# A change to a kernel

A Trainium2 kernel in raw Bass. Each change is traced through the code before it is run; then its result is given, and at the end why.

## The inputs

From the reference program:

~~~python
kernel_name = 'mk_decoder_preln_d1_seqx_r4_fae1e5'
~~~

The reference program's inputs, by name, type and shape:

~~~text
x: float32 [2, 1024, 256]
ctx_768: float32 [2, 154, 192]
L0_attn_Wq: float32 [256, 256]
L0_attn_bq: float32 [256]
L0_attn_Wk: float32 [256, 256]
L0_attn_bk: float32 [256]
L0_attn_Wv: float32 [256, 256]
L0_attn_bv: float32 [256]
L0_attn_Wo: float32 [256, 256]
L0_attn_bo: float32 [256]
L0_xattn_w_q: float32 [256, 1024]
L0_xattn_w_k: float32 [192, 1024]
L0_xattn_w_v: float32 [192, 1024]
L0_xattn_w_o: float32 [1024, 256]
L0_xattn_b_o: float32 [256]
L0_ffn_w_router: float32 [16, 256]
L0_ffn_gate_up_proj: float32 [16, 256, 1024]
L0_ffn_down_proj: float32 [16, 512, 256]
L0_ffn_w_gate: float32 [512, 256]
L0_ffn_w_up: float32 [512, 256]
L0_ffn_w_down: float32 [256, 512]
~~~

## The kernel

This version passes the check below. Parts that the changes do not touch are left out, as marked.

~~~python
from contextlib import ExitStack
import numpy as np
import concourse.bass as bass
from concourse import mybir
F32 = mybir.dt.float32
BF16 = mybir.dt.bfloat16
U32 = mybir.dt.uint32
I32 = mybir.dt.int32
ALU = mybir.AluOpType
ACT = mybir.ActivationFunctionType
AX = mybir.AxisListType
P = 128
B, S, C = 2, 1024, 256
CB = 4
CT = CB * P
NCH = B * S // CT
FC = C // P
NBLK = B * S // P
EPS = 1e-5
NEG = -1.0e30
H, HD = 16, 16
GH = 4
NG = B * H // GH
VW = 32
SELF_SCALE = HD ** -0.5
Q_PART = (0, 0, 0, 1, 1, 2)
K_PART = (0, 1, 2, 0, 1, 0)
NPROD = len(Q_PART)
RUNS = ((0, 3), (3, 2), (5, 1))
KROWS = NPROD * HD
KROWS_M = KROWS + 3
QB = S // P
STEPS = [(qc, kb) for qc in range(S // CT) for kb in [*range(qc * CB, (qc + 1) * CB), *range(qc * CB)]]
NST = len(STEPS)
UNITS = [(h, qb) for h in range(GH) for qb in (0,1,2,3,4,5,6,7)]
NU = len(UNITS)
UNITS_AT = {2: 4, 3: 4, 4: 4, 5: 4, 6: 4, 7: 4, 8: 4, 9: 4}
UNIT_STEPS = list(UNITS_AT)
assert sum(UNITS_AT.values()) == NU
SPLIT_STEP = UNIT_STEPS[-1] + 1
TURN_STEP = (CB + 1, 1)
TURNS = NU + 3
P_SLOTS, S_SLOTS = 8, 3
XH, XD = 16, 64
SK, CD = 154, 192
CK = CD // 2
PAIRS = XH // 2
PK = 2 * SK
KC = 103
NKC = 3
XI = XH * XD
XSCALE = XD ** -0.5
XU = PAIRS * CB
T_LAG, PV_LAG = 3, 5
E, F = 16, 512
FF = F // P
WS = 4
NT = 32
def bcast_rows(v):
    return v.rearrange("(o n) -> o n", o=1).to_broadcast((P, v.shape[0]))
def build(nc, x, ctxT, wq, bq, wk, bk, wv, bv, wo, bo, wqx, wkx, wvx, wox, box, wr, wgu, wdn, wsg, wsu, wsd, out):
    parts_d = nc.dram_tensor("qk_parts", (3, 2, B, C, S), BF16, kind="Internal").ap()
    vx_d = nc.dram_tensor("cross_values", (B, SK, XI), F32, kind="Internal").ap()
    xg_d = nc.dram_tensor("expert_rows_in", (NT * P, C), F32, kind="Internal").ap()
    yg_d = nc.dram_tensor("expert_rows_out", (NT * P, C), F32, kind="Internal").ap()
    with ExitStack() as ctx:
        def sb(name, shape, dt=F32, where=ctx):
            return where.enter_context(nc.sbuf_tensor(name, shape, dt))
        def sem(name):
            return ctx.enter_context(nc.semaphore(name))
        x_all = sb("x_all", [P, NBLK, C])
        ident = sb("ident", [P, P])
        identb = sb("identb", [P, P], BF16)
        maskq = sb("maskq", [P, P], BF16)
        maskk = sb("maskk", [P, P], BF16)
        before = sb("before", [P, P], BF16)
        onesb = sb("onesb", [P, P], BF16)
        xn_all = sb("xn_all", [P, NBLK, C])
        stats = sb("stats", [P, CB, 6])
        mv = sb("mv", [P, CB, 2])
# ... lines 81 to 87 left out
        wr_s = sb("wr_s", [P, FC, E])
        zeros = sb("zeros", [P, C])
        with ExitStack() as attn:
            y_tok = sb("y_tok", [P, NG // 2, QB, 2 * GH * HD], F32, attn)
# ... lines 92 to 128 left out
                xnT_all = sb("xnT_all", [P, FC, B * S], F32, late)
                wsg_s = sb("wsg_s", [P, FC, F], F32, late)
                wsu_s = sb("wsu_s", [P, FC, F], F32, late)
                wsd_s = sb("wsd_s", [P, FF, C], F32, late)
        with ExitStack() as moe:
            sgl = sb("sgl", [P, CT], F32, moe)
            shT = sb("shT", [P, FF, CT], F32, moe)
            lg_all = sb("lg_all", [P, NBLK, E], F32, moe)
            mx = sb("mx", [P, NBLK], F32, moe)
            emx = sb("emx", [P, NBLK], F32, moe)
            score = sb("score", [P, NBLK], F32, moe)
            em99 = sb("em99", [P, E], F32, moe)
            cand = sb("cand", [P, NBLK, E], F32, moe)
            pick = sb("pick", [P, NBLK], F32, moe)
            onehot = sb("onehot", [P, NBLK, E], F32, moe)
            onehotb = sb("onehotb", [P, NBLK, E], BF16, moe)
            steps128 = sb("steps128", [P, NBLK], F32, moe)
            over = sb("over", [P, E, NBLK], F32, moe)
            tiles = sb("tiles", [P, E], F32, moe)
            ones_e = sb("ones_e", [P, E], F32, moe)
            ends = sb("ends", [P, E], F32, moe)
            base_t = sb("base", [P, E], F32, moe)
            posf = sb("posf", [P, NBLK], F32, moe)
            pos = sb("pos", [P, NBLK], U32, moe)
            tno = sb("tno", [1, NT], F32, moe)
            passed = sb("passed", [1, NT, E], F32, moe)
            eotf = sb("eotf", [1, NT], F32, moe)
            eot = sb("eot", [1, NT], I32, moe)
            act_s = [sb(f"act{s}", [P, FF, P], F32, moe) for s in range(2)]
            hT = [sb(f"hT{s}", [P, FF, P], F32, moe) for s in range(2)]
            yo = [sb(f"yo{s}", [P, C], F32, moe) for s in range(2)]
            xgT = [sb(f"xgT{s}", [P, FC, P], F32, moe) for s in range(2)]
            xg = [sb(f"xg{s}", [P, C], F32, moe) for s in range(WS)]
            wgu_s = [sb(f"wgu{s}", [P, FC, 2 * F], F32, moe) for s in range(WS)]
            wdn_s = [sb(f"wdn{s}", [P, FF, C], F32, moe) for s in range(WS)]
        ps = ctx.enter_context(nc.psum_tensor("ps", [P, 8, 512], F32))
        passed_wait = {e: sem(f"passed_{e}") for e in ("dve", "pool", "pe")}
        def wait_apart(eng, name, which, value):
            eng.wait_ge(which, value)
            eng.sem_inc(passed_wait[name], 1)
        class Use:
            def __init__(self, n, slot):
                self.n, self.slot = n, slot
        def use_before(j):
            return Use(j, j % 2)
        def units_of(k):
            first = sum(n for kk, n in UNITS_AT.items() if kk < k)
            return range(first, first + UNITS_AT[k])
        def use_of(g, s, what, u=0, last=False):
            before_out = units_of(TURN_STEP[0])[-1] + 1
            j = {"unit": u + (u >= before_out), "out0": before_out, "max": NU + 1, "out1": NU + 2}[what]
            if last:
                j = {"out0": 0, "out1": 1}[what]
            return Use(g * TURNS + (NU + 1 + j), (NU + 1 + s * TURNS + j) % 2)
        MT_ALL = NU + 1 + (NG - 1) * TURNS + 2 + 2
        class Chain:
            def __init__(self, eng, name):
                self.eng, self.sem, self.base, self.n = eng, sem(name), 0, 0
            def add(self, ins):
                ins.then_inc(self.sem, 1)
                self.n += 1
            def wait(self):
                self.eng.wait_ge(self.sem, self.base + self.n)
            def wait_apart(self, name):
                wait_apart(self.eng, name, self.sem, self.base + self.n)
            def turn(self, i, per):
                self.start, self.per = self.base + self.n, per
                self.base, self.n = i * per + self.start, 0
            def turned(self, turns):
                assert self.n == self.per, (self.n, self.per)
                self.base, self.n = self.start + turns * self.per, 0
# ... lines 200 to 202 left out
        in_cross, in_shared = sem("in_cross"), sem("in_shared")
        zero_rows = sem("zero_rows")
        kx_ready, kx_act, kx_dve = sem("kx_ready"), sem("kx_act"), sem("kx_dve")
        vc_ready, vc_act, vc_dve, vc_out = sem("vc_ready"), sem("vc_act"), sem("vc_dve"), sem("vc_out")
        var_ready, rstd_ready, xn_ready = sem("var_ready"), sem("rstd_ready"), sem("xn_ready")
        t1_ready, xnT_ready = sem("t1_ready"), sem("xnT_ready")
        qk_ready, qk_taken, hi_ready, v_ready, v_taken = sem("qk_ready"), sem("qk_taken"), sem("hi_ready"), sem("v_ready"), sem("v_taken")
        qf_free, mid_ready, lo_ready = sem("qf_free"), sem("mid_ready"), sem("lo_ready")
        hi_out, mid_out, lo_out = sem("hi_out"), sem("mid_out"), sem("lo_out")
        bo_added = sem("bo_added")
        q_in = [sem(f"stack_in{s}") for s in range(2)]
        vp_ready = [sem(f"vp_ready{s}") for s in range(2)]
        shift_in = [sem(f"shift_in{s}") for s in range(2)]
        m_ready, m_taken = sem("m_ready"), sem("m_taken")
        shift_ready = sem("shift_ready")
        s_ready, p_ready, pv_done, o_copied = sem("s_ready"), sem("p_ready"), sem("pv_done"), sem("o_copied")
        ty_ready, yT_ready, wo_done, xn2_ready, box_added = sem("ty_ready"), sem("yT_ready"), sem("wo_done"), sem("xn2_ready"), sem("box_added")
        t2_ready, xnT2_ready = sem("t2_ready"), sem("xnT2_ready")
        vx_free, vx_in = sem("vx_free"), sem("vx_in")
        t3_ready, xnT3_ready = sem("t3_ready"), sem("xnT3_ready")
        var2_ready, rstd2_ready = sem("var2_ready"), sem("rstd2_ready")
        qx_ready, qx_taken = sem("qx_ready"), sem("qx_taken")
        sx_ready, mx_ready, ex_ready, px_ready = sem("sx_ready"), sem("mx_ready"), sem("ex_ready"), sem("px_ready")
        tx_ready, tx_act, tx_dve = sem("tx_ready"), sem("tx_act"), sem("tx_dve")
        ox_ready, ox_act, ox_dve = sem("ox_ready"), sem("ox_act"), sem("ox_dve")
        wox_done, x2_ready, xn3_ready, lg_ready = sem("wox_done"), sem("x2_ready"), sem("xn3_ready"), sem("lg_ready")
        mxl_ready, exp_ready, oh_ready, rank_ready, tno_ready = sem("mxl_ready"), sem("exp_ready"), sem("oh_ready"), sem("rank_ready"), sem("tno_ready")
        xs_ready, pos_ready, eot_ready, scattered = sem("xs_ready"), sem("pos_ready"), sem("eot_ready"), sem("scattered")
        gs_ready, us_ready, gs_silu, hs_ready, us_taken, ds_ready, ds_taken = (sem(n) for n in ("gs_ready", "us_ready", "gs_silu", "hs_ready", "us_taken", "ds_ready", "ds_taken"))
        w_in = [sem(f"w_in{s}") for s in range(WS)]
        xg_in = [sem(f"xg_in{s}") for s in range(WS)]
        te_ready, xgT_ready, ge_ready, ue_ready, silu_ready, he_ready, de_ready, yo_ready = (sem(n) for n in ("te_ready", "xgT_ready", "ge_ready", "ue_ready", "silu_ready", "he_ready", "de_ready", "yo_ready"))
        yo_out = [sem(f"yo_out{s}") for s in range(2)]
        gathered = [sem(f"gathered{n}") for n in range(4)]
        out_ready, stored = sem("out_ready"), sem("stored")
        block = ctx.enter_context(nc.Block())
        @block.sync
        def _(sp):
            def rows(w):
                return w.rearrange("(t p) n -> p t n", p=P)
            def load_context_and_weights():
                sp.dma_start(ctx_s[:], ctxT.rearrange("(t p) n -> p t n", p=CK)).then_inc(in_ctx, 16)
                sp.dma_start(wkx_s[:], wkx.rearrange("(t p) n -> p t n", p=CK)).then_inc(in_ctx, 16)
                sp.dma_start(wvx_s[:], wvx.rearrange("(t p) n -> p t n", p=CK)).then_inc(in_ctx, 16)
                sp.dma_start(x_all[:], x.rearrange("b (k p) c -> p (b k) c", p=P)).then_inc(in_x, 16)
                for n, w in enumerate((wq, wk, wv)):
                    sp.dma_start(wqkv[:, :, n, :], rows(w)).then_inc(in_qkv, 16)
                for n, b_ in enumerate((bq, bk)):
                    sp.dma_start(bqk[:, 2 * n:2 * n + 2], b_.rearrange("(t p) -> p t", p=P), allow_slow_non_contiguous=True).then_inc(in_qkv, 16)
                sp.dma_start(bv_s[:], bcast_rows(bv)).then_inc(in_qkv, 16)
                sp.dma_start(bo_s[:], bcast_rows(bo)).then_inc(in_rest, 16)
                sp.dma_start(box_s[:], bcast_rows(box)).then_inc(in_rest, 16)
                sp.dma_start(wo_s[:], rows(wo)).then_inc(in_rest, 16)
                sp.dma_start(wr_s[:], rows(wr)).then_inc(in_rest, 16)
                sp.wait_ge(ready_zero, 1)
                for t in range(NT):
                    sp.dma_start(xg_d[t * P:(t + 1) * P, :], zeros[:]).then_inc(zero_rows, 16)
            def store_parts(b, cc):
                c = b * 2 + cc
                for j, (ready, done) in enumerate(((hi_ready, hi_out), (mid_ready, mid_out), (lo_ready, lo_out))):
                    for qk in range(2):
                        dst = parts_d[j, qk, bass.ds(b, 1), :, bass.ds(cc * CT, CT)].rearrange("o (m p) t -> p (o m) t", p=P)
                        if qk == 0:
                            sp.wait_ge(ready, c + 1)
                        sp.dma_start(dst, qp[:, j, 2 * qk:2 * qk + 2, :]).then_inc(done, 16)
            def load_stacks(g, s):
                for part, st, qk in ((Q_PART, qst, 0), (K_PART, kst, 1)):
                    for j, n in RUNS:
                        if qk == 0:
                            src = parts_d[part[j]:part[j] + 1, qk].to_broadcast((n, B, C, S))
                        else:
                            src = parts_d[part[j]:part[j] + n, qk]
                        src = src.rearrange("a b (g d h) t -> a (b g) d (h t)", h=GH, d=HD)[:, bass.ds(g, 1)]
                        sp.dma_start(st[s][HD * j:HD * (j + n), :, :].rearrange("p h t -> p (h t)"),
                                     src.rearrange("a o d n -> a (o d) n")).then_inc(q_in[s], 16)
            def load_shift(g, s):
                sp.wait_ge(shift_ready, g + 1)
                for j in range(3):
                    sp.dma_start(qst[s][KROWS + j:KROWS + j + 1, :, :].rearrange("o h (b q) -> o (h b) q", q=P),
                                 nmp[:, j, :]).then_inc(shift_in[s], 16)
            load_context_and_weights()
            sp.wait_ge(vc_act, 4)
            sp.wait_ge(vc_dve, 4)
            sp.dma_start(vx_d.rearrange("b (k p) n -> p b k n", p=SK // 2), vtmp[:]).then_inc(vc_out, 16)
            sp.sem_inc(hi_out, 32)
            sp.sem_inc(mid_out, 32)
# ... lines 289 to 313 left out
            sp.wait_ge(vc_out, 16)
            with sp.Fori(0, B) as b:
                sp.wait_ge(vx_free, b + 1)
                src = vx_d[bass.ds(b, 1)].rearrange("o k (m h d) -> (o k) m h d", m=PAIRS, h=2)
                r = 2 * KC - SK
                for rows_, c, h, k0 in (((0, KC), 0, 0, 0), ((0, SK - KC), 1, 0, KC), ((SK - KC, KC), 1, 1, 0),
                                        ((0, SK - r), 2, 1, r)):
                    n = rows_[1] - rows_[0]
                    sp.dma_start(vx[rows_[0]:rows_[1], :, c, XD * h:XD * h + XD], src[k0:k0 + n, :, h, :]).then_inc(vx_in, 16)
                del r
            sp.wait_ge(eot_ready, 1)
            sp.wait_ge(scattered, 16 * NBLK)
            def load_tile(t, s):
                e = sp.value_load(eot[0:1, bass.ds(t, 1)], min_val=0, max_val=E - 1)
                row = sp.snap(t)
                sp.dma_start(xg[s][:], xg_d.rearrange("(t p) c -> t p c", p=P)[bass.ds(row, 1)].rearrange("o p c -> (o p) c")).then_inc(xg_in[s], 16)
                sp.dma_start(wgu_s[s][:], wgu[bass.ds(e, 1)].rearrange("o (t p) n -> p (o t) n", p=P)).then_inc(w_in[s], 16)
                sp.dma_start(wdn_s[s][:], wdn[bass.ds(e, 1)].rearrange("o (t p) n -> p (o t) n", p=P)).then_inc(w_in[s], 16)
            for s in range(WS):
                load_tile(s, s)
            with sp.Fori(1, NT // WS) as i:
                for s in range(WS):
                    sp.wait_ge(de_ready, i * WS + (s + 1 - WS))
                    load_tile(i * WS + s, s)
            for n in range(4):
                sp.wait_ge(out_ready, n + 1)
                sp.dma_start(out.rearrange("b (k p) c -> p (b k) c", p=P)[:, 4 * n:4 * n + 4, :], x_all[:, 4 * n:4 * n + 4, :]).then_inc(stored, 16)
            sp.wait_ge(stored, 64)
        @block.gpsimd
        def _(pool):
            chain = Chain(pool, "pool_chain")
            def do(ins):
                chain.add(ins)
                chain.wait()
            def tri(t, op, fill, base=0):
                return pool.affine_select(out=t[:], in_=t[:], compare_op=op, fill=fill, base=base,
                                          pattern=[[-1, P]], channel_multiplier=1)
            def powers(ready, done, turn):
                wait_apart(pool, "pool", ready, turn + 1)
                do(pool.tensor_scalar(vpe[:], mv[:, :, 1], EPS, None, ALU.add))
                pool.tensor_tensor(rstd[:], vpe[:], mhalf[:], ALU.pow).then_inc(done, 1)
            do(pool.memset(zeros[:], 0.0))
            pool.sem_inc(ready_zero, 1)
            do(pool.memset(ident[:], 0.0))
            do(tri(ident, ALU.not_equal, 1.0))
            do(pool.memset(identb[:], 0.0))
            do(tri(identb, ALU.not_equal, 1.0))
            pool.sem_inc(ready_const, 1)
            do(pool.memset(kx[:], 0.0))
            pool.sem_inc(ready_zero, 1)
            do(pool.memset(mhalf[:], -0.5))
            with pool.Fori(0, NCH) as c:
                chain.turn(c, 1)
                powers(var_ready, rstd_ready, c)
            chain.turned(NCH)
            do(pool.memset(maskq[:], 0.0))
            do(tri(maskq, ALU.is_ge, NEG))
            do(pool.memset(maskk[:], NEG))
            do(tri(maskk, ALU.is_gt, 0.0))
            do(pool.memset(before[:], 0.0))
            do(tri(before, ALU.is_ge, 1.0))
# ... lines 375 to 384 left out
            for k in range(NBLK):
                ins = pool.tensor_tensor(x_all[:, k, :], x_all[:, k, :], bo_s[:], ALU.add)
                chain.add(ins)
            chain.wait()
            pool.sem_inc(bo_added, 1)
            def copy_values(g, s):
                src = v_all[:].rearrange("p b g k n -> p (b g) k n")[:, bass.ds(g, 1)].rearrange("p o k (h d) -> p (o k) h d", h=GH)
                pool.tensor_copy(vp[s][:, :, :, 0:HD], src).then_inc(vp_ready[s], 1)
            pool.wait_ge(v_taken, NCH + 1)
            copy_values(0, 0)
            copy_values(1, 1)
            with pool.Fori(1, NG // 2) as i:
                for s in range(2):
                    pool.wait_ge(pv_done, i * (2 * NST) + ((s - 1) * NST + 2))
                    copy_values(i * 2 + s, s)
            pool.wait_ge(o_copied, 2 * NG + 1)
            do(pool.memset(px[:], 0.0))
            pool.sem_inc(vx_free, 1)
            for c in range(NCH):
                powers(var2_ready, rstd2_ready, c)
                pool.wait_ge(xn2_ready, c + 1)
                for k in range(c * CB, c * CB + CB):
                    chain.add(pool.tensor_tensor(x_all[:, k, :], x_all[:, k, :], box_s[:], ALU.add))
                chain.wait()
                pool.sem_inc(box_added, 1)
            with pool.Fori(0, NCH) as c:
                chain.turn(c, 1)
                powers(var2_ready, rstd2_ready, c + NCH)
            chain.turned(NCH)
            pool.wait_ge(ox_act, NCH * PAIRS // 2)
            pool.wait_ge(ox_dve, NCH * PAIRS // 2)
            do(pool.iota(em99[:], [[1, E]], base=-99, channel_multiplier=0, allow_small_or_imprecise_dtypes=True))
            do(pool.iota(steps128[:], [[P, NBLK]], base=0, channel_multiplier=0, allow_small_or_imprecise_dtypes=True))
            do(pool.iota(tno[:], [[1, NT]], base=0, channel_multiplier=0, allow_small_or_imprecise_dtypes=True))
            do(pool.memset(ones_e[:], 1.0))
            pool.sem_inc(tno_ready, 1)
            pool.wait_ge(zero_rows, 16 * NT)
            pool.wait_ge(pos_ready, 1)
            for k in range(NBLK):
                pool.wait_ge(xs_ready, k + 1)
                pool.indirect_dma_start(out=xg_d, out_offset=bass.IndirectOffsetOnAxis(ap=pos[:, k:k + 1], axis=0),
                                        in_=xn_all[:, k, :], in_offset=None).then_inc(scattered, 16)
            pool.wait_ge(scattered, 16 * NBLK)
            for s in range(2):
                pool.wait_ge(yo_out[s], 16 * (NT // 2 + 1))
            for k in range(NBLK):
                pool.indirect_dma_start(out=xn_all[:, k, :], out_offset=None, in_=yg_d,
                                        in_offset=bass.IndirectOffsetOnAxis(ap=pos[:, k:k + 1], axis=0)).then_inc(gathered[k // 4], 16)
        @block.scalar
        def _(act):
            act.sem_inc(p_ready, S_SLOTS)
            act.sem_inc(qk_taken, 1)
            act.wait_ge(ready_zero, 2)
            for m in range(PAIRS):
                act.wait_ge(kx_ready, m + 1)
                act.copy(kx[0:XD, :, m, 0:SK], ps[0:XD, m % 4, 0:B * SK].rearrange("p (b k) -> p b k", b=B)).then_inc(kx_act, 1)
            for n in range(0, 8, 2):
                act.wait_ge(vc_ready, n + 1)
                act.copy(vtmp[:, n // 4, n // 2 % 2, 0:512], ps[0:SK // 2, 4 + n % 4, :]).then_inc(vc_act, 1)
            act.wait_ge(in_qkv, 96)
            act.wait_ge(vc_out, 16)
            with act.Fori(0, NCH) as c:
                act.wait_ge(t1_ready, c + 1)
                act.copy(xnT[:], ps[:, 0:2, :]).then_inc(xnT_ready, 1)
                act.wait_ge(qf_free, c + 1)
                act.wait_ge(hi_out, c * 32 + 32)
                for n in range(4):
                    act.wait_ge(qk_ready, c * 4 + (n + 1))
                    act.activation(qf[:, n, :], ps[:, 2 + n, :], ACT.Identity, bias=bqk[:, n:n + 1])
                    ins = act.activation(qp[:, 0, n, :], ps[:, 2 + n, :], ACT.Identity, bias=bqk[:, n:n + 1])
                ins.then_inc(hi_ready, 1)
                act.wait_ge(hi_ready, c + 1)
                act.sem_inc(qk_taken, 1)
            def exps(g, k):
                qc, kb = STEPS[k]
                n = (qc + 1) * CT - max(qc * CT, kb * P)
                act.wait_ge(pv_done, g * NST + (k + 1))
                for h in range(GH):
                    v = k * GH + h
                    act.wait_ge(s_ready, g * (NST * GH) + (v + 1))
                    act.activation(probs[:, v % P_SLOTS, 0:n], ps[:, 4 + v % S_SLOTS, 0:n], ACT.Exp, scale=SELF_SCALE).then_inc(p_ready, 1)
# ... lines 466 to 468 left out
            def copy_output(g, qc):
                act.wait_ge(pv_done, g * NST + ((CB, NST)[qc] + 2))
                act.copy(osb[:, qc, :], ps[:, 7, :]).then_inc(o_copied, 1)
            def steps_from_2(g):
                for k in range(2, NST):
                    exps(g, k)
                    if k == CB:
                        copy_output(g, 0)
# ... lines 477 to 510 left out
                        act.wait_ge(mx_ready, c * XU + (u + 1))
                        for h in range(2):
                            ins = act.activation(px[:, u % 4, SK * h:SK * h + SK], ps[:, (0, 1, 4, 5)[u % 4], SK * h:SK * h + SK], ACT.Exp,
                                                 bias=nmx[:, u % 4, h:h + 1], accum_out=smx[:, u % 4, h:h + 1])
                        ins.then_inc(ex_ready, 1)
                    w = u - PV_LAG - 1
                    if w % CB == CB - 1 and w > 0 and w // CB % 2 == 0 and w // CB < PAIRS:
                        act.wait_ge(ox_ready, c * PAIRS + (w // CB + 1))
                        act.copy(qT[:, w // CB, :], ps[:, 2, :]).then_inc(ox_act, 1)
            def copy_turned(c):
                act.wait_ge(t3_ready, c + 1)
                act.copy(xnT_all[:, :, c * CT:(c + 1) * CT], ps[:, 4 + c % 2 * 2:6 + c % 2 * 2, :]).then_inc(xnT3_ready, 1)
            def silu_shared(c):
                for m in range(FF):
                    act.wait_ge(gs_ready, c * FF + (m + 1))
                    act.wait_ge(hs_ready, c * FF + (m + 1))
                    act.activation(sgl[:], ps[:, 2, :], ACT.Silu).then_inc(gs_silu, 1)
            for c in range(NCH - 1):
                copy_turned(c)
            silu_shared(0)
            copy_turned(NCH - 1)
            silu_shared(1)
            act.wait_ge(mxl_ready, 1)
            act.activation(emx[:], mx[:], ACT.Exp, scale=-1.0).then_inc(exp_ready, 1)
            with act.Fori(2, NCH) as c:
                silu_shared(c)
            for s in range(2):
                act.sem_inc(yo_out[s], 16)
            def put_rows(t, s, i1):
                act.wait_ge(de_ready, t + 1)
                act.wait_ge(yo_out[s], i1 * 16)
                act.copy(yo[s][:], ps[:, 6 + s, 0:C]).then_inc(yo_ready, 1)
                dst = yg_d.rearrange("(t p) c -> t p c", p=P)[bass.ds(t, 1)].rearrange("o p c -> (o p) c")
                act.wait_ge(yo_ready, t + 1)
                act.dma_start(dst, yo[s][:]).then_inc(yo_out[s], 16)
            def silu(t, s):
                act.wait_ge(ge_ready, t + 1)
                act.activation(act_s[s][:], ps[:, 2 + 2 * s, :].rearrange("p (f q) -> p f q", f=FF), ACT.Silu).then_inc(silu_ready, 1)
            silu(0, 0)
            with act.Fori(0, NT // 2 - 1) as i:
                silu(i * 2 + 1, 1)
                put_rows(i * 2, 0, i + 1)
                silu(i * 2 + 2, 0)
                put_rows(i * 2 + 1, 1, i + 1)
            silu(NT - 1, 1)
            put_rows(NT - 2, 0, NT // 2)
            put_rows(NT - 1, 1, NT // 2)
        @block.tensor
        def _(pe):
            def mm(out_, lhsT, rhs, start, stop):
                return pe.matmul(out_, lhsT, rhs, start=start, stop=stop, skip_group_check=True)
            pe.wait_ge(in_ctx, 48)
            for m in range(PAIRS):
                if m >= 4:
                    pe.wait_ge(kx_act, m - 3)
                    pe.wait_ge(kx_dve, m - 3)
                for t in range(2):
# ... lines 568 to 577 left out
            def turn_rows(src, bank, done):
                for k in range(CB):
                    for f in range(FC):
                        ins = pe.transpose(ps[:, bank + f, k * P:(k + 1) * P], src(k, f), ident[:])
                ins.then_inc(done, 1)
# ... lines 583 to 588 left out
            for c in range(NCH):
                pe.wait_ge(xn_ready, c + 1)
                turn_rows(lambda k, f: xn_all[:, c * CB + k, f * P:(f + 1) * P], 0, t1_ready)
                pe.wait_ge(xnT_ready, c + 1)
                pe.wait_ge(qk_taken, c + 1)
# ... lines 594 to 602 left out
            def max_unit(use, s, u):
                h, qb = UNITS[u]
                keys = (qb + 1) * P
                slot = 2 * use.slot
                pe.wait_ge(m_taken, use.n + 1)
                lhsT = qst[s][0:KROWS, h, qb * P:(qb + 1) * P]
                for k0 in range(0, keys, 512):
                    n = min(512, keys - k0)
                    mm(ps[:, slot + k0 // 512, 0:n], lhsT, kst[s][0:KROWS, h, k0:k0 + n], True, False)
                d = qb * P
                mm(ps[:, slot + d // 512, d % 512:d % 512 + P], identb[:], maskq[:], False, True).then_inc(m_ready, 1)
            def turn_max(use):
                pe.wait_ge(m_taken, use.n + 2)
                pe.transpose(ps[:, 2 * use.slot, 0:P], nmax[:], ident[:]).then_inc(m_ready, 1)
            def turn_output(use, g, qc):
                pe.wait_ge(o_copied, g * 2 + (qc + 2))
                pe.wait_ge(m_taken, use.n + 1)
                for k in range(CB):
                    ins = pe.transpose(ps[:, 2 * use.slot, k * P:(k + 1) * P], osb[:, qc, k * P:(k + 1) * P], ident[:])
                ins.then_inc(m_ready, 1)
# ... lines 623 to 636 left out
            def values(g, s, k):
                qc, kb = STEPS[k]
                q0 = max(qc * CT, kb * P)
                n = (qc + 1) * CT - q0
                if k in (0, CB):
                    pe.wait_ge(o_copied, g * 2 + (qc + 1))
                pe.wait_ge(p_ready, g * (NST * GH) + (k * GH + GH + S_SLOTS))
                for h in range(GH):
                    ins = mm(ps[VW * h:VW * h + VW, 7, q0 - qc * CT:CT], vp[s][:, kb, h, :], probs[:, (k * GH + h) % P_SLOTS, 0:n],
                             k in (0, CB), k in (CB - 1, NST - 1))
                ins.then_inc(pv_done, 1)
# ... lines 648 to 654 left out
            def first_steps(g, s, i1):
                pe.wait_ge(vp_ready[s], i1)
                pe.wait_ge(shift_in[s], i1 * 48)
                scores(g, s, 0)
# ... lines 659 to 664 left out
                        def some(h):
                            for u in units[len(units) * h // GH:len(units) * (h + 1) // GH]:
                                max_unit(use_of(g, s, "unit", u), 1 - s, u)
# ... lines 668 to 675 left out
            def turn_group(g, s, next_i1):
                steps_from_2(g, s, next_i1)
                first_steps(g + 1, 1 - s, next_i1)
                values(g, s, NST - 1)
                scores(g + 1, 1 - s, 1)
                turn_output(use_of(g, s, "out1"), g, 1)
                values(g + 1, 1 - s, 0)
# ... lines 683 to 695 left out
            def project(c):
                pe.wait_ge(yT_ready, c + 1)
                for k in range(CB):
                    for f in range(FC):
                        ins = mm(ps[:, 2 + c % 2 * 2 + k // 2, k % 2 * C:(k % 2 + 1) * C], yT[c % 2][:, f, k * P:(k + 1) * P], wo_s[:, f, :], f == 0, f == FC - 1)
                ins.then_inc(wo_done, 1)
            def turn_normed(c):
                pe.wait_ge(xn2_ready, c + 1)
                if c >= 1:
                    pe.wait_ge(xnT2_ready, c)
                turn_rows(lambda k, f: xn_all[:, c * CB + k, f * P:(f + 1) * P], 6, t2_ready)
            for c in range(NCH):
                b, qb = c // 2, c % 2 * CB
# ... lines 709 to 763 left out
            def turn_for_moe(c):
                pe.wait_ge(xn3_ready, c + 1)
                if c >= 2:
                    pe.wait_ge(xnT3_ready, c - 1)
                turn_rows(lambda k, f: xn_all[:, c * CB + k, f * P:(f + 1) * P], 4 + c % 2 * 2, t3_ready)
            def shared_expert(c):
                for m in range(FF):
# ... lines 771 to 778 left out
                pe.wait_ge(us_taken, c * FF + (FF + 1))
                pe.wait_ge(ds_taken, c + 1)
                for k in range(CB):
                    for m in range(FF):
# ... lines 783 to 799 left out
            for k in range(NBLK - 1):
                n = NBLK - 1 - k
                mm(ps[:, 0, (k + 1) * E:NBLK * E], onesb[:], onehotb[:, k:k + 1, :].to_broadcast((P, n, E)), False, k == NBLK - 2)
            for k in range(NBLK):
                ins = mm(ps[:, 1, 0:E], onesb[:], onehotb[:, k, :], k == 0, k == NBLK - 1)
# ... lines 805 to 807 left out
            def turn_tile(t, s, i1):
                pe.wait_ge(xg_in[s], i1 * 16)
                for f in range(FC):
                    ins = pe.transpose(ps[:, s % 2, f * P:(f + 1) * P], xg[s][:, f * P:(f + 1) * P], ident[:])
                ins.then_inc(te_ready, 1)
            def gate_up(t, s, i1):
                pe.wait_ge(w_in[s], i1 * 32)
                pe.wait_ge(xgT_ready, t + 1)
                for half, done in ((0, ge_ready), (1, ue_ready)):
                    for m in range(FF):
                        for f in range(FC):
                            ins = mm(ps[:, 2 + 2 * (s % 2) + half, m * P:(m + 1) * P], wgu_s[s][:, f, half * F + m * P:half * F + (m + 1) * P],
                                     xgT[s % 2][:, f, :], f == 0, f == FC - 1)
                    ins.then_inc(done, 1)
            def down(t, s):
                pe.wait_ge(he_ready, t + 1)
                for m in range(FF):
                    ins = mm(ps[:, 6 + s % 2, 0:C], hT[s % 2][:, m, :], wdn_s[s][:, m, :], m == 0, m == FF - 1)
                ins.then_inc(de_ready, 1)
            pe.wait_ge(ds_taken, NCH + 1)
            turn_tile(0, 0, 1)
            gate_up(0, 0, 1)
            turn_tile(1, 1, 1)
            def tile(t, s, i):
                gate_up(t + 1, (s + 1) % WS, i + 1 + (s + 1) // WS)
                down(t, s)
                turn_tile(t + 2, (s + 2) % WS, i + 1 + (s + 2) // WS)
            with pe.Fori(0, NT // WS - 1) as i:
                for s in range(WS):
                    tile(i * WS + s, s, i)
            i = NT // WS - 1
            for s in range(WS - 2):
                tile(i * WS + s, s, i)
            gate_up(NT - 1, WS - 1, NT // WS)
            down(NT - 2, WS - 2)
            down(NT - 1, WS - 1)
        @block.vector
        def _(dve):
            chain = Chain(dve, "dve_chain")
            def do(ins):
                chain.add(ins)
                chain.wait()
            def norm(block_of, out_of, var, rst, done, turn):
                for k in range(CB):
                    ins = dve.bn_stats(stats[:, k, :], block_of(k))
                    chain.add(ins)
                chain.wait_apart("dve")
                for k in range(CB):
                    ins = dve.bn_aggr(mv[:, k, :], stats[:, k, :])
                ins.then_inc(var, 1)
                dve.wait_ge(rst, turn + 1)
                for k in range(CB):
                    for o in out_of(k):
                        ins = dve.tensor_scalar(o, block_of(k), mv[:, k, 0:1], rstd[:, k:k + 1], ALU.subtract, ALU.mult)
                ins.then_inc(done, 1)
            dve.sem_inc(v_taken, 1)
# ... lines 864 to 876 left out
            with dve.Fori(0, NCH) as c:
                chain.turn(c, CB)
                norm(lambda k: x_all[:, bass.ds(c * CB + k, 1), :].rearrange("p o c -> p (o c)"),
                     lambda k: [xn_all[:, bass.ds(c * CB + k, 1), :].rearrange("p o c -> p (o c)")],
                     var_ready, rstd_ready, xn_ready, c)
            chain.turned(NCH)
            dve.wait_ge(in_qkv, 96)
            with dve.Fori(0, B) as b:
                with dve.Fori(0, S // CT) as cc:
                    c = b * 2 + cc
                    dve.wait_ge(hi_ready, c + 1)
                    chain.turn(c, 1)
                    do(dve.tensor_tensor(qr[:], qf[:], qp[:, 0], ALU.subtract))
                    dve.sem_inc(qf_free, 1)
# ... lines 891 to 896 left out
                    for k in range(CB):
                        ins = dve.tensor_tensor(v_all[:, bass.ds(b, 1), :, bass.ds(cc * CB + k, 1), :].rearrange("p o g q n -> p (o g) (q n)"),
                                                ps[:, 6 + k // 2, k % 2 * C:(k % 2 + 1) * C].rearrange("p (g n) -> p g n", g=GH),
                                                bv_s[:].rearrange("p (g n) -> p g n", g=GH), ALU.add)
                    ins.then_inc(v_taken, 1)
                    dve.wait_ge(lo_ready, c + 1)
            chain.turned(NCH)
            def take_max(use, u):
                h, qb = UNITS[u]
                keys = (qb + 1) * P
                slot = 2 * use.slot
                dve.wait_ge(m_ready, use.n + 1)
                dve.tensor_reduce(nmax[:, h * QB + qb:h * QB + qb + 1], ps[:, slot:slot + 2, :].rearrange("p a n -> p (a n)")[:, 0:keys], AX.X, ALU.max,
                                  negate=True).then_inc(m_taken, 1)
            def split_max(use):
                dve.wait_ge(m_ready, use.n + 1)
                t = ps[0:NU, 2 * use.slot, 0:P]
                do(dve.tensor_copy(nmp[:, 0, :], t))
                dve.tensor_tensor(nmr[:], t, nmp[:, 0, :], ALU.subtract).then_inc(m_taken, 1)
                dve.wait_ge(m_taken, use.n + 3)
                do(dve.tensor_copy(nmp[:, 1, :], nmr[:]))
                dve.tensor_tensor(nmp[:, 2, :], nmr[:], nmp[:, 1, :], ALU.subtract).then_inc(shift_ready, 1)
            def take_output(use, i, s, qc):
                dve.wait_ge(m_ready, use.n + 1)
                o = ps[:, 2 * use.slot, :].rearrange("p (k h w) -> p k h w", k=CB, h=GH)
                do(dve.reciprocal(rsum[:, qc], o[:, :, :, HD:HD + 1]))
                dst = y_tok[:, bass.ds(i, 1), qc * CB:(qc + 1) * CB, s * GH * HD:(s + 1) * GH * HD].rearrange("p o k (h d) -> p (o k) h d", h=GH)
                dve.tensor_tensor(dst, o[:, :, :, 0:HD], rsum[:, qc].to_broadcast((P, CB, GH, HD)), ALU.mult).then_inc(m_taken, 1)
            def steps_from_2(i, s, lookahead):
                g = i * 2 + s
                for k in range(2, NST):
                    if lookahead and k in UNIT_STEPS:
                        for u in units_of(k):
                            take_max(use_of(g, s, "unit", u), u)
                    if lookahead and k == SPLIT_STEP:
                        split_max(use_of(g, s, "max"))
                    if k == TURN_STEP[0]:
                        take_output(use_of(g, s, "out0", last=not lookahead), i, s, 0)
# ... lines 935 to 937 left out
            with dve.Fori(0, NG // 2 - 1) as i:
                chain.turn(i, 8)
                for s in range(2):
                    steps_from_2(i, s, True)
                    take_output(use_of(i * 2 + s, s, "out1"), i, s, 1)
            chain.turned(NG // 2 - 1)
            i = NG // 2 - 1
            steps_from_2(i, 0, True)
# ... lines 946 to 949 left out
            for c in range(NCH):
                dve.wait_ge(wo_done, c + 1)
                xc = x_all[:, c * CB:(c + 1) * CB, :]
                do(dve.tensor_tensor(xc, xc, ps[:, 2 + c % 2 * 2:4 + c % 2 * 2, :].rearrange("p a (k c) -> p (a k) c", k=2), ALU.add))
                norm(lambda k: x_all[:, c * CB + k, :], lambda k: [xn_all[:, c * CB + k, :]], var2_ready, rstd2_ready, xn2_ready, c)
            dve.wait_ge(vx_free, 1)
            with dve.Fori(0, NCH) as c:
                chain.turn(c, CB + 1 + XU)
                def rows(k):
                    return x_all[:, bass.ds(c * CB + k, 1), :].rearrange("p o c -> p (o c)")
                xc = x_all[:, bass.ds(c * CB, CB), :]
                for u in range(XU + PV_LAG + 2):
                    w = u - T_LAG - 1
# ... lines 963 to 968 left out
                    if u < XU:
                        dve.wait_ge(sx_ready, c * XU + (u + 1))
                        dve.tensor_reduce(nmx[:, u % 4, :], ps[:, (0, 1, 4, 5)[u % 4], 0:PK].rearrange("p (h k) -> p h k", h=2), AX.X, ALU.max,
                                          negate=True).then_inc(mx_ready, 1)
                    w = u - 1
                    if 0 <= w < XU:
                        dve.wait_ge(ex_ready, c * XU + (w + 1))
                        do(dve.reciprocal(rsx[:, w % 4, :], smx[:, w % 4, :]))
                        for h in range(2):
                            pp = px[:, w % 4, SK * h:SK * h + SK]
                            ins = dve.tensor_scalar(pp, pp, rsx[:, w % 4, h:h + 1], None, ALU.mult)
                        ins.then_inc(px_ready, 1)
                    w = u - PV_LAG - 1
# ... lines 982 to 985 left out
                dve.wait_ge(box_added, c + 1)
                chain.add(dve.tensor_tensor(xc, xc, ps[:, 0:2, :].rearrange("p a (k c) -> p (a k) c", k=2), ALU.add))
                chain.wait_apart("dve")
                dve.sem_inc(x2_ready, 1)
                norm(rows, lambda k: [xn_all[:, bass.ds(c * CB + k, 1), :].rearrange("p o c -> p (o c)")],
                     var2_ready, rstd2_ready, xn3_ready, c + NCH)
            chain.turned(NCH)
            dve.sem_inc(hs_ready, 1)
            dve.sem_inc(us_taken, 1)
            dve.sem_inc(ds_taken, 1)
            dve.sem_inc(gs_silu, 1)
            def gate_shared(c):
                for m in range(FF):
                    dve.wait_ge(gs_silu, c * FF + (m + 2))
                    dve.wait_ge(us_ready, c * FF + (m + 1))
                    dve.tensor_tensor(shT[:, m, :], sgl[:], ps[:, 3, :], ALU.mult).then_inc(us_taken, 1)
                    dve.wait_ge(us_taken, c * FF + (m + 2))
                    dve.sem_inc(hs_ready, 1)
                dve.wait_ge(ds_ready, c + 1)
                xc = x_all[:, bass.ds(c * CB, CB), :]
                do(dve.tensor_tensor(xc, xc, ps[:, 4:6, :].rearrange("p a (k c) -> p (a k) c", k=2), ALU.add))
                dve.sem_inc(ds_taken, 1)
            gate_shared(0)
            dve.wait_ge(tno_ready, 1)
# ... lines 1010 to 1012 left out
            def per_block(t):
                return t[:].rearrange("p (k o) -> p k o", o=1).to_broadcast(shape)
            def per_expert(t):
                return t[:].rearrange("p (o e) -> p o e", o=1).to_broadcast(shape)
            dve.tensor_reduce(mx[:], lg_all[:], AX.X, ALU.max).then_inc(mxl_ready, 1)
            dve.wait_ge(mxl_ready, 1)
            do(dve.tensor_tensor(cand[:], lg_all[:], per_block(mx), ALU.is_ge))
            do(dve.tensor_tensor(cand[:], cand[:], per_expert(em99), ALU.mult))
            do(dve.tensor_reduce(pick[:], cand[:], AX.X, ALU.min))
            do(dve.tensor_tensor(onehot[:], per_expert(em99), per_block(pick), ALU.is_equal))
            dve.tensor_copy(onehotb[:], onehot[:]).then_inc(oh_ready, 1)
            gate_shared(1)
            dve.wait_ge(rank_ready, 1)
            do(dve.tensor_tensor(over[:], ps[:, 1, 0:E].rearrange("p (e o) -> p e o", o=1).to_broadcast((P, E, NBLK)),
                                 steps128[:].rearrange("p (o k) -> p o k", o=1).to_broadcast((P, E, NBLK)), ALU.is_gt))
            do(dve.tensor_reduce(tiles[:], over[:], AX.X, ALU.add))
            do(dve.tensor_tensor_scan(ends[:], ones_e[:], tiles[:], 0.0, ALU.mult, ALU.add))
            do(dve.tensor_tensor(passed[:], ends[0:1, :].rearrange("p (o e) -> p o e", o=1).to_broadcast((1, NT, E)),
                                 tno[:].rearrange("p (t o) -> p t o", o=1).to_broadcast((1, NT, E)), ALU.is_le))
            do(dve.tensor_reduce(eotf[:], passed[:], AX.X, ALU.add))
            do(dve.tensor_scalar(eotf[:], eotf[:], float(E - 1), None, ALU.min))
            dve.tensor_copy(eot[:], eotf[:]).then_inc(eot_ready, 1)
            do(dve.tensor_tensor(base_t[:], ends[:], tiles[:], ALU.subtract))
            do(dve.tensor_scalar(base_t[:], base_t[:], float(P), None, ALU.mult))
            do(dve.tensor_tensor(cand[:], ps[:, 0, 0:NBLK * E].rearrange("p (k e) -> p k e", e=E), per_expert(base_t), ALU.add))
            do(dve.tensor_tensor(cand[:], cand[:], onehot[:], ALU.mult))
            do(dve.tensor_reduce(posf[:], cand[:], AX.X, ALU.add))
            dve.tensor_copy(pos[:], posf[:]).then_inc(pos_ready, 1)
            dve.wait_ge(exp_ready, 1)
            do(dve.tensor_scalar(score[:], emx[:], 1.0, None, ALU.add))
            do(dve.reciprocal(score[:], score[:]))
            for k in range(NBLK):
                dve.tensor_scalar(xn_all[:, k, :], xn_all[:, k, :], score[:, k:k + 1], None, ALU.mult).then_inc(xs_ready, 1)
            with dve.Fori(0, NCH - 2) as i:
                chain.turn(i, 1)
                gate_shared(i + 2)
            chain.turned(NCH - 2)
            def take_rows(t, s):
                dve.wait_ge(te_ready, t + 1)
                dve.tensor_copy(xgT[s][:], ps[:, s, 0:C].rearrange("p (f q) -> p f q", f=FC)).then_inc(xgT_ready, 1)
            def gated(t, s):
                dve.wait_ge(silu_ready, t + 1)
                dve.wait_ge(ue_ready, t + 1)
                dve.tensor_tensor(hT[s][:], act_s[s][:], ps[:, 3 + 2 * s, :].rearrange("p (f q) -> p f q", f=FF), ALU.mult).then_inc(he_ready, 1)
            take_rows(0, 0)
            gated(0, 0)
            take_rows(1, 1)
            with dve.Fori(0, NT // 2 - 1) as i:
                gated(i * 2 + 1, 1)
                take_rows(i * 2 + 2, 0)
                gated(i * 2 + 2, 0)
                take_rows(i * 2 + 3, 1)
            gated(NT - 1, 1)
            for n in range(4):
                dve.wait_ge(gathered[n], 64)
                xc = x_all[:, 4 * n:4 * n + 4, :]
                dve.tensor_tensor(xc, xc, xn_all[:, 4 * n:4 * n + 4, :], ALU.add).then_inc(out_ready, 1)
_OUT = ("out_dram", (B, S, C))
def kernel(**inputs):
    import concourse.bacc as bacc
    from concourse.bass_utils import run_bass_kernel_spmd
    def a(name):
        return np.asarray(inputs[name])
    def by_group(w):
        return w.reshape(-1, H // GH, GH, HD).swapaxes(-1, -2).reshape(w.shape)
    arrays = {
        "x": a("x"), "ctxT": a("ctx_768").transpose(2, 0, 1).reshape(CD, B * SK),
        "wq": by_group(a("L0_attn_Wq")), "bq": by_group(a("L0_attn_bq")),
        "wk": by_group(a("L0_attn_Wk")), "bk": by_group(a("L0_attn_bk")),
        "wv": a("L0_attn_Wv"), "bv": a("L0_attn_bv"), "wo": a("L0_attn_Wo"), "bo": a("L0_attn_bo"),
        "wqx": a("L0_xattn_w_q"), "wkx": a("L0_xattn_w_k"), "wvx": a("L0_xattn_w_v"), "wox": a("L0_xattn_w_o"), "box": a("L0_xattn_b_o"),
        "wr": a("L0_ffn_w_router").T, "wgu": a("L0_ffn_gate_up_proj"), "wdn": a("L0_ffn_down_proj"),
        "wsg": a("L0_ffn_w_gate").T, "wsu": a("L0_ffn_w_up").T, "wsd": a("L0_ffn_w_down").T,
    }
    arrays = {k: np.ascontiguousarray(v) for k, v in arrays.items()}
    nc = bacc.Bacc("TRN2", target_bir_lowering=False, num_devices=1)
    aps = {k: nc.dram_tensor(k + "_dram", v.shape, mybir.dt.from_np(v.dtype), kind="ExternalInput").ap() for k, v in arrays.items()}
    out = nc.dram_tensor(_OUT[0], _OUT[1], F32, kind="ExternalOutput").ap()
    build(nc, **aps, out=out)
    r = run_bass_kernel_spmd(nc, [{k + "_dram": v for k, v in arrays.items()}], core_ids=[0])
    return np.asarray(r.results[0][_OUT[0]])
~~~

## The check

Each version is built for the chip and then run in the instruction-level simulator with its race detector on. The run must end, and the outputs must be finite and agree with the reference within bounds. A version can fail by a data race, a semaphore race, a deadlock, NaN or inf, wrong values, a read of memory that it has not written, or a refusal by the build. The simulator fills memory that was never written with NaN and refuses most reads of bytes that still belong to an earlier tile. The race detector takes semaphore waits and drains, with what follows from them, as order. Queue order serves between TensorE's matmuls and transposes, except in the row-tile case below; on another engine it does not order a compute instruction's write after an earlier compute instruction's read, whatever the distance. It also counts as data races, when nothing orders them, two engines on one PSUM bank and 32-partition quadrant, reads included; two matmuls from different row tiles of one tiling mode into one bank and quadrant; and two Pool instructions in which different Q7 cores both read or both write the same 16 partitions, the cores being counted from each operand's start partition. A wait on an engine's compute instruction covers its earlier compute instructions. Most reads of SBUF or PSUM bytes last written under another tensor's name are refused, padding included.

## Change 1, to the kernel above

~~~diff
--- before.py
+++ after.py
@@ -154,6 +154,9 @@
             passed = sb("passed", [1, NT, E], F32, moe)
             eotf = sb("eotf", [1, NT], F32, moe)
             eot = sb("eot", [1, NT], I32, moe)
+            used = sb("used", [1, NT], F32, moe)
+            usedn = sb("usedn", [1, 2], F32, moe)
+            filled = sb("filled", [1, 2], I32, moe)
             act_s = [sb(f"act{s}", [P, FF, P], F32, moe) for s in range(2)]
             hT = [sb(f"hT{s}", [P, FF, P], F32, moe) for s in range(2)]
             yo = [sb(f"yo{s}", [P, C], F32, moe) for s in range(2)]
@@ -234,6 +237,7 @@
         te_ready, xgT_ready, ge_ready, ue_ready, silu_ready, he_ready, de_ready, yo_ready = (sem(n) for n in ("te_ready", "xgT_ready", "ge_ready", "ue_ready", "silu_ready", "he_ready", "de_ready", "yo_ready"))
         yo_out = [sem(f"yo_out{s}") for s in range(2)]
         gathered = [sem(f"gathered{n}") for n in range(4)]
+        filled_ready = sem("filled_ready")
         out_ready, stored = sem("out_ready"), sem("stored")
         block = ctx.enter_context(nc.Block())
         @block.sync
@@ -257,6 +261,8 @@
                 sp.wait_ge(ready_zero, 1)
                 for t in range(NT):
                     sp.dma_start(xg_d[t * P:(t + 1) * P, :], zeros[:]).then_inc(zero_rows, 16)
+                for t in range(E, NT):
+                    sp.dma_start(yg_d[t * P:(t + 1) * P, :], zeros[:]).then_inc(zero_rows, 16)
             def store_parts(b, cc):
                 c = b * 2 + cc
                 for j, (ready, done) in enumerate(((hi_ready, hi_out), (mid_ready, mid_out), (lo_ready, lo_out))):
@@ -339,6 +345,8 @@
                 sp.wait_ge(out_ready, n + 1)
                 sp.dma_start(out.rearrange("b (k p) c -> p (b k) c", p=P)[:, 4 * n:4 * n + 4, :], x_all[:, 4 * n:4 * n + 4, :]).then_inc(stored, 16)
             sp.wait_ge(stored, 64)
+            for s in range(2):
+                sp.wait_ge(yo_out[s], 16 * (NT // 2 + 1))
         @block.gpsimd
         def _(pool):
             chain = Chain(pool, "pool_chain")
@@ -418,18 +426,28 @@
             do(pool.iota(tno[:], [[1, NT]], base=0, channel_multiplier=0, allow_small_or_imprecise_dtypes=True))
             do(pool.memset(ones_e[:], 1.0))
             pool.sem_inc(tno_ready, 1)
-            pool.wait_ge(zero_rows, 16 * NT)
+            pool.wait_ge(zero_rows, 16 * (2 * NT - E))
             pool.wait_ge(pos_ready, 1)
             for k in range(NBLK):
                 pool.wait_ge(xs_ready, k + 1)
                 pool.indirect_dma_start(out=xg_d, out_offset=bass.IndirectOffsetOnAxis(ap=pos[:, k:k + 1], axis=0),
                                         in_=xn_all[:, k, :], in_offset=None).then_inc(scattered, 16)
+            pool.wait_ge(filled_ready, 1)
             pool.wait_ge(scattered, 16 * NBLK)
+            counts = [pool.value_load(filled[0:1, s:s + 1], min_val=16 * (E // 2 + 1), max_val=16 * (NT // 2 + 1)) for s in range(2)]
             for s in range(2):
-                pool.wait_ge(yo_out[s], 16 * (NT // 2 + 1))
+                wait_apart(pool, "pool", yo_out[s], counts[s])
             for k in range(NBLK):
                 pool.indirect_dma_start(out=xn_all[:, k, :], out_offset=None, in_=yg_d,
                                         in_offset=bass.IndirectOffsetOnAxis(ap=pos[:, k:k + 1], axis=0)).then_inc(gathered[k // 4], 16)
+            pool.wait_ge(ds_taken, NCH + 1)
+            for n in range(4):
+                pool.wait_ge(gathered[n], 64)
+                for k in range(4 * n, 4 * n + 4):
+                    ins = pool.tensor_tensor(x_all[:, k, :], x_all[:, k, :], xn_all[:, k, :], ALU.add)
+                    chain.add(ins)
+                chain.wait()
+                pool.sem_inc(out_ready, 1)
         @block.scalar
         def _(act):
             act.sem_inc(p_ready, S_SLOTS)
@@ -536,6 +554,7 @@
                 silu_shared(c)
             for s in range(2):
                 act.sem_inc(yo_out[s], 16)
+            act.wait_ge(zero_rows, 16 * (2 * NT - E))
             def put_rows(t, s, i1):
                 act.wait_ge(de_ready, t + 1)
                 act.wait_ge(yo_out[s], i1 * 16)
@@ -1038,6 +1057,10 @@
             do(dve.tensor_tensor(cand[:], cand[:], onehot[:], ALU.mult))
             do(dve.tensor_reduce(posf[:], cand[:], AX.X, ALU.add))
             dve.tensor_copy(pos[:], posf[:]).then_inc(pos_ready, 1)
+            do(dve.tensor_tensor(used[:], ends[0:1, E - 1:E].to_broadcast((1, NT)), tno[:], ALU.is_gt))
+            do(dve.tensor_reduce(usedn[:], used[:].rearrange("o (i s) -> o s i", s=2), AX.X, ALU.add))
+            do(dve.tensor_scalar(usedn[:], usedn[:], 16.0, 16.0, ALU.mult, ALU.add))
+            dve.tensor_copy(filled[:], usedn[:]).then_inc(filled_ready, 1)
             dve.wait_ge(exp_ready, 1)
             do(dve.tensor_scalar(score[:], emx[:], 1.0, None, ALU.add))
             do(dve.reciprocal(score[:], score[:]))
@@ -1063,10 +1086,6 @@
                 gated(i * 2 + 2, 0)
                 take_rows(i * 2 + 3, 1)
             gated(NT - 1, 1)
-            for n in range(4):
-                dve.wait_ge(gathered[n], 64)
-                xc = x_all[:, 4 * n:4 * n + 4, :]
-                dve.tensor_tensor(xc, xc, xn_all[:, 4 * n:4 * n + 4, :], ALU.add).then_inc(out_ready, 1)
 _OUT = ("out_dram", (B, S, C))
 def kernel(**inputs):
     import concourse.bacc as bacc
~~~

### Trace

1. The diff, hunk by hunk.
- SBUF: new `used` [1,32] F32, `usedn` [1,2] F32, `filled` [1,2] I32 in the `moe` scope.
- New semaphore `filled_ready`.
- SP: 16 more zero DMAs into `yg_d` tiles 16..31, on `zero_rows`.
- SP end: waits `yo_out[s] >= 272`.
- Pool: `zero_rows` wait becomes 768; waits `filled_ready`; loads `counts` from `filled`; waits `yo_out[s] >= counts[s]` through `wait_apart`; gathers; takes over the final add into `x_all` and the `out_ready` increments.
- ACT: waits `zero_rows >= 768` before the expert loop.
- DVE: four instructions compute `filled`.
- DVE: the final add loop is removed.

2. `zero_rows`. 32 + 16 DMAs of 16 each give 768, and 16·(64−16) = 768. Both waits ask for the full total, so only all increments together meet them. The ACT wait orders the zeroing of `yg_d` tile t before `act.dma_start(dst, yo[s][:])` to the same tile. `zeros` is read after `sp.wait_ge(ready_zero, 1)` as before.

3. The value of `filled`. `ends[0, 15]` is T, the number of tiles in use. `used[t] = T > t`; the view `"o (i s) -> o s i"` sums by parity, so `usedn = 16·n_s + 16` with n_0 = ceil(T/2), n_1 = floor(T/2). `tno` is covered by `dve.wait_ge(tno_ready, 1)`, `ends` by `do`. Each new tensor is written before it is read, `used` and `usedn` with `do` between. Could the new tensors alias attention buffers still in use? They are written after `rank_ready`, at the point where `eotf` and `posf` of the same scope are written, and the neighbour `tensor_copy(pos...)` touches other bytes. All operands are SBUF on partition 0.

4. The bounds of `value_load`. 2048 tokens in tiles of 128 need T ≥ 16, so n_s ≥ 8 and the count is at least 144 = 16·(8+1). T = Σ ceil(count_e/128) ≤ 31, so the count is at most 272. Both bounds hold. T = 16 needs every expert count to be a multiple of 128; drawn inputs will put T strictly between 16 and 32. The load follows `pool.wait_ge(filled_ready, 1)`.

5. What the new `yo_out` wait means. ACT seeds each with 16; tile t adds 16 to `yo_out[t % 2]`. Take T = 24: both counts are 208 = 16 + 12·16, tiles 0, 2, ..., 22 on slot 0 and 1, ..., 23 on slot 1. So every tile named by `pos` has been stored when Pool passes. No deadlock arises: 208 ≤ 272, and the ACT loop depends on nothing that Pool does after `scattered`.

6. Can different increments meet the wait at 208? The Trainium skill, "DMA: Bandwidth & Descriptors", warns that two DMAs in flight on one semaphore can fill each other's count. In `put_rows(t, s, i1)` the line `act.wait_ge(yo_out[s], i1 * 16)` precedes the DMA. For t = 24, i = 12, i1 = 13, the wait is 208, so the DMA of tile 24 is issued only after the semaphore holds 208. For t = 0 the wait is 16, for t = 30 it is 256. One DMA is in flight per slot, and 208 is reached by one set of increments only. The increment to 224 is not ordered after Pool's wait, but a `wait_ge` stays true as the value grows, and `sp.wait_ge(de_ready, ...)` is overtaken in that manner. This suspicion is weak but depends on the detector's handling of a register-valued wait.

7. The gather against the later stores. After the wait at 208, Pool issues `indirect_dma_start(out=xn_all[:, k, :], in_=yg_d, in_offset=pos...)`. ACT continues: `put_rows(24, 0, 13)` through `put_rows(31, 1, 16)` write `yg_d` rows 3072..4095. Nothing makes ACT wait for `gathered`, and Pool no longer waits for these stores; the old wait of 272 ordered them. Are the same bytes touched? `pos` = `base_t` + rank lies below T·128 = 3072, so the rows actually fetched are disjoint from tiles 24..31. The operand, however, is all of `yg_d`. If the detector books the whole operand as read, tiles 24..31 race with unordered DMA writes. If it books the indexed rows, nothing overlaps. The Trainium skill does not say which.

8. The added zeroing bears on this. Tiles 16..31 are exactly those that may be unwritten when the gather starts, since tiles 0..15 are always covered by step 4. No indexed row lies in an unstored tile, so the zeroing serves only a check that looks at the whole source operand. With it, every byte of `yg_d` has been written before the gather: tiles 0..15 by ACT, 16..31 by SP. A read of unwritten memory is closed under both readings. The race of step 7 is not closed by it under the whole-operand reading. On the machine, a gather moves one row per index, and the printed code gives no overlap of bytes really moved.

9. The gather's write into `xn_all`. Earlier readers: the scatters, covered by `pool.wait_ge(scattered, 16 * NBLK)`; DVE's scaling, covered by `xs_ready` up to 16; the PE transposes in `turn_for_moe`, which precede on PE the matmuls behind `rank_ready`, hence `pos_ready`. These orders did not rest on the 272 wait.

10. The final add on Pool. The removed block carried `dve.wait_ge(gathered[n], 64)`, which moves along, and DVE's own order after `gate_shared`. The last writer of `x_all` is `do(dve.tensor_tensor(xc, xc, ps[:, 4:6, :]...))` followed by `dve.sem_inc(ds_taken, 1)`. The seed 1 plus four chunks gives 5 = `NCH + 1`, which Pool waits for. Operands are SBUF only, legal for GpSimd. All start at partition 0 with 128 partitions, so each Q7 core keeps its own 16 partitions. The four adds of a group touch different k. `chain` stands outside any turn after `chain.turned(NCH)`, so `chain.wait()` counts 4 more each n, then `out_ready` goes 1..4 and SP stores blocks 4n..4n+3. Group n+1 writes other blocks than the store of group n reads.

11. The end of the run. SP reaches `out_ready` only after issuing tile 31's loads, then waits `stored >= 64` and `yo_out[s] >= 272` = 16 + 16·16, so no store is left in flight. `passed_wait["pool"]` exists and is only incremented. Space grows by a few hundred bytes. Parts of `shared_expert` are left out; the change does not alter them.

12. Weighing. Counts, bounds, first writes and the moved add all close on printed lines. No fault is certain. The riskiest new access is the gather from `yg_d` beside ACT's stores of tiles T..31: `wait_apart(pool, "pool", yo_out[s], counts[s])` orders the tiles in use, and `pos < 128·T` keeps the fetched rows apart from the rest. If the detector books the whole source operand, a DRAM data race comes first; a semaphore complaint at the register-valued wait, or a build refusal of the Pool `value_load`, ranks below. The forecast is a narrow pass, since the bytes really accessed are disjoint.

Verdict before the run: it passes the check (chance of passing: 57 in 100).

### Result

The version passed the check.

## Why change 1 passed

A near version failed with a semaphore race:

~~~text
SemaphoreRace: The program ends on core 0 but no engine of the core is ordered after these semaphore increments. Wait for each on core 0 before the program ends (a plain Pool drain also waits for Pool's own DMAs):
  semaphore $210 yo_out0: Activation (I-1699) (incremented it to 272)
  semaphore $211 yo_out1: Activation (I-1704) (incremented it to 272)
~~~

From that version to this one (the hunks that bear on the fault; 4 others are left out):

~~~diff
--- before.py
+++ after.py
@@ -344,4 +346,6 @@
                 sp.dma_start(out.rearrange("b (k p) c -> p (b k) c", p=P)[:, 4 * n:4 * n + 4, :], x_all[:, 4 * n:4 * n + 4, :]).then_inc(stored, 16)
             sp.wait_ge(stored, 64)
+            for s in range(2):
+                sp.wait_ge(yo_out[s], 16 * (NT // 2 + 1))
         @block.gpsimd
         def _(pool):
@@ -431,10 +435,18 @@
             pool.wait_ge(filled_ready, 1)
             pool.wait_ge(scattered, 16 * NBLK)
+            counts = [pool.value_load(filled[0:1, s:s + 1], min_val=16 * (E // 2 + 1), max_val=16 * (NT // 2 + 1)) for s in range(2)]
             for s in range(2):
-                n = pool.value_load(filled[0:1, s:s + 1], min_val=16 * (NT // 4 + 1), max_val=16 * (NT // 2 + 1))
-                pool.wait_ge(yo_out[s], n)
+                wait_apart(pool, "pool", yo_out[s], counts[s])
             for k in range(NBLK):
                 pool.indirect_dma_start(out=xn_all[:, k, :], out_offset=None, in_=yg_d,
                                         in_offset=bass.IndirectOffsetOnAxis(ap=pos[:, k:k + 1], axis=0)).then_inc(gathered[k // 4], 16)
+            pool.wait_ge(ds_taken, NCH + 1)
+            for n in range(4):
+                pool.wait_ge(gathered[n], 64)
+                for k in range(4 * n, 4 * n + 4):
+                    ins = pool.tensor_tensor(x_all[:, k, :], x_all[:, k, :], xn_all[:, k, :], ALU.add)
+                    chain.add(ins)
+                chain.wait()
+                pool.sem_inc(out_ready, 1)
         @block.scalar
         def _(act):
~~~

The weakest place is the shortened Pool wait. Before the change, `pool.wait_ge(yo_out[s], 16 * (NT // 2 + 1))` ordered the gather after all 32 stores and was also the one wait that covered the last increments of `yo_out`. The count now comes from `filled`: 16 plus 16 per tile in use on that slot. Where a slot has unused tiles, it falls below 272.

The near version left that gap open. Its message names `yo_out0` (I-1699) and `yo_out1` (I-1704), incremented to 272 = 16 + 16·16, likely the `act.dma_start(dst, yo[s][:])` of tiles 30 and 31. The rule comes from the message: some engine must be ordered after each of these DMA increments before the program ends. `act.wait_ge(yo_out[s], i1 * 16)` reaches only 256. This version adds `sp.wait_ge(yo_out[s], 16 * (NT // 2 + 1))` at the end of SP, which waits for 272. The Trainium skill, "DMA: Bandwidth & Descriptors", states that only the full completion count shows the data landed.

The gather holds because `pos` stays within the tiles in use, which the Pool wait covers; the check raised no race against the later stores. A version differing in the SP wait alone was not run, and the simulator pass settles nothing about the chip.

The trace in hindsight. Step 11 held the line that the near version lacked, the final `yo_out[s] >= 272`; steps 5 and 6 ordered the gather after the stores of the tiles in use, and step 7 left open how the detector treats the later stores. The result settles three doubts for these inputs in the simulator: the gather from `yg_d` beside later stores is not reported as a race (step 7), the register-valued wait is accepted (step 6), and the Pool `value_load` builds (step 12). Step 8's reading of what the zeroing serves was a guess. Step 9's path from `turn_for_moe` to `rank_ready`, and step 3's argument that the new tensors do not alias live attention buffers because they are written after `rank_ready`, rested on TensorE lines that are left out.

To carry over. When a wait for a DMA semaphore's full count is shortened to a data-dependent count, check whether it was also the wait that covered the last increments; if so, some engine must still be ordered after those increments before the program ends, for example by a wait for the full total (for Pool's own DMAs a plain Pool drain also serves).
